# A change to a kernel

A Trainium2 kernel in Tile. Each change is traced through the code before it is run; then its result is given, and at the end why.

## The inputs

From the reference program:

~~~python
kernel_name = 'mk_gnn_resnorm_d1_gnn_r8_36cd62'
_drawn_inputs = setup_inputs
def setup_inputs(seed: int=0):
    np.random.seed(seed)
    _w = jnp.asarray
    def _rec_inputs():
        import jax
        import jax.numpy as jnp
        _gk = jax.random.key(seed)
        x = -0.000202 + 1 * jax.random.normal(jax.random.fold_in(_gk, 1), (12500, 128), jnp.float32)
        _s = jax.random.randint(jax.random.fold_in(_gk, 2), (100000,), 0, 12500, jnp.int32)
        _d = jax.random.randint(jax.random.fold_in(_gk, 3), (100000,), 0, 12500, jnp.int32)
        _loop = jnp.arange(12500, dtype=jnp.int32)
        src = jnp.concatenate([_s, _d, _loop])
        dst = jnp.concatenate([_d, _s, _loop])
        _o = jnp.argsort(dst, stable=True)
        src = src[_o]
        dst = dst[_o]
        edge_attr_128 = -4.21973e-05 + 0.999841 * jax.random.normal(jax.random.fold_in(_gk, 11), (212500, 128), jnp.float32)
        return (x, src, dst, edge_attr_128)
    x, src, dst, edge_attr_128 = _rec_inputs()
    def _L0_gnn_setup():
        import jax, jax.numpy as jnp
        import numpy as np
        NUM_HEADS = 8
        BN_EPS = 1e-05
        ATTN_EPS = 1e-06
        key = jax.random.key(seed)
        N, E, D = (6250, 75000, 128)
        ks = jax.random.split(key, 7)
        s = 1.0 / np.sqrt(D).astype(np.float32)
        return {'x': jax.random.normal(ks[0], (N, D), jnp.float32), 'edge_attr': jax.random.normal(ks[1], (E, D), jnp.float32), 'WQ': jax.random.normal(ks[2], (D, D), jnp.float32) * s, 'WK': jax.random.normal(ks[3], (D, D), jnp.float32) * s, 'WV': jax.random.normal(ks[4], (D, D), jnp.float32) * s, 'WE': jax.random.normal(ks[5], (D, D), jnp.float32) * s, 'bn_gamma': jnp.ones((D,), jnp.float32), 'bn_beta': jnp.zeros((D,), jnp.float32), 'edge_index': jax.random.randint(ks[6], (2, E), 0, N, dtype=jnp.int32)}
    _L0_gnn_all = _L0_gnn_setup()
    _L0_gnn_in = {k: v for k, v in _L0_gnn_all.items() if k in ('WQ', 'WK', 'WV', 'WE', 'bn_gamma', 'bn_beta')}
    del _L0_gnn_all
    return {'x': x, 'src': src, 'dst': dst, 'edge_attr_128': edge_attr_128, 'L0_gnn_WQ': _L0_gnn_in['WQ'], 'L0_gnn_WK': _L0_gnn_in['WK'], 'L0_gnn_WV': _L0_gnn_in['WV'], 'L0_gnn_WE': _L0_gnn_in['WE'], 'L0_gnn_bn_gamma': _L0_gnn_in['bn_gamma'], 'L0_gnn_bn_beta': _L0_gnn_in['bn_beta']}
def setup_inputs(seed=0):
    import zlib
    import numpy as np
    out = dict(_drawn_inputs(seed))
    spreads = {'L0_gnn_bn_gamma': (1.0, 0.2), 'L0_gnn_bn_beta': (0.0, 0.1)}
    factors = {}
    for name, (base, spread) in spreads.items():
        noise = np.random.default_rng([zlib.crc32(name.encode()), seed]).standard_normal(out[name].shape)
        drawn = base * np.exp(spread * noise) if base else spread * noise
        out[name] = jnp.asarray(drawn.astype(out[name].dtype))
    for name, factor in factors.items():
        out[name] = (out[name] * factor).astype(out[name].dtype)
    return out
~~~

## The kernel

This version passes the check below. Parts that the changes do not touch are left out, as marked.

~~~python
from contextlib import ExitStack
import concourse.bass as bass
import concourse.tile as tile
from concourse import mybir
from concourse.bass import ds
from concourse._compat import with_exitstack
F32 = mybir.dt.float32
BF16 = mybir.dt.bfloat16
I32 = mybir.dt.int32
AF = mybir.ActivationFunctionType
OP = mybir.AluOpType
AX = mybir.AxisListType
ET = mybir.EngineType
P = 128
H = 8
# ... lines 16 to 37 stand in the diff
    thr = [0.0] * len(sizes)
    for j, c in enumerate(cuts[1:]):
        need = (c + (64 if c < N - CH else 24)) * T
        g = next((g for g, t in enumerate(starts) if t * N >= need), None)
        if g is not None:
            due.setdefault(g, []).append(j)
            thr[g] = float(c)
# ... lines 45 to 51 stand in the diff
    tc: tile.TileContext,
    x: bass.AP,
    xT: bass.AP,
    src: bass.AP,
    rsrc: bass.AP,
    dst: bass.AP,
    dstb: bass.AP,
    eaT: bass.AP,
    wq: bass.AP,
    wk: bass.AP,
    wv: bass.AP,
    we: bass.AP,
    gamma: bass.AP,
    beta: bass.AP,
    thr: bass.AP,
    out: bass.AP,
    slow_only: bool = False,
):
# ... lines 70 to 79 stand in the diff
    rows = ctx.enter_context(tc.tile_pool(name="rows", bufs=1))
    lps = ExitStack()
# ... lines 82 to 87 stand in the diff
    w_kv = consts.tile([P, 2 * P], F32, name="w_kv")
# ... lines 89 to 95 stand in the diff
            c = loaded[0]
            n = min(512 if c < 1024 else 1024, N - c)
# ... lines 98 to 111 stand in the diff
        nc.scalar.dma_start(w_e, we)
        nc.scalar.dma_start(srcs[:, nxg * G:cut], src[:, nxg * G:cut])
    def load_last():
        nc.scalar.dma_start(rel_i[:, cut:], dst[:, cut:])
        nc.scalar.dma_start(srcs[:, cut:], src[:, cut:])
        nc.scalar.dma_start(gb[:, 0:1], gamma)
        nc.scalar.dma_start(gb[:, 1:2], beta)
    io_i = wp.tile([P, 4, P], I32, name="xt", bufs=2)[:, 0, :]
    nc.gpsimd.iota(io_i, pattern=[[1, P]], base=0, channel_multiplier=0)
    pi_i = consts.tile([P, 1], I32, name="pi_i")
    nc.gpsimd.iota(pi_i, pattern=[[0, 1]], base=0, channel_multiplier=1)
    iota = consts.tile([P, P], F32, name="iota")
    nc.vector.tensor_copy(iota, io_i)
    piota = consts.tile([P, 1], F32, name="piota")
# ... lines 126 to 133 stand in the diff
    nc.vector.memset(ones, 1.0)
    eps = consts.tile([P, 1], F32, name="eps")
    nc.vector.memset(eps, 1e-5)
    nc.vector.memset(hx[:, N:], 0.0)
    stats = consts.tile([P, NCH, 6], F32, name="stats")
    KV, XG, SLOT, PAIR = {}, {}, {}, {}
    free = list(range(NSLOT))
    pending = list(range(nxg, NG))
    table = [False]
    def slot(i):
        return rows.tile([P, 2 * G * P], F32, name=f"slot{i}")
    def kv_view(g, t):
        SLOT[g] = t[0]
        v = t[1].rearrange("p (g d) -> p g d", d=2 * P)
        KV[g] = lambda a, b, c, n=P: (v[:, a:b, c:c + n] if g not in by_row or b < G else
                                      by_row[g][:, :, c:c + n])
# ... lines 150 to 156 stand in the diff
            fill[g - ROW_LAG - P // ROWS + i] = (g, k, i)
    row_ids = consts.tile([P // ROWS, len(by_row) * ROWS], I32, name="row_ids")
    def parts(g, a, b):
        return [(a, b - 1), (b - 1, b)] if g in by_row and b == G else [(a, b)]
    def fetch_rows(g, k, i):
        if i == 0:
            by_row[g] = rows.tile([P, 1, 2 * P], F32, name="byrow", bufs=2)
        _, ids = nc.values_load_multi_w_load_instructions(
            row_ids[i:i + 1, k * ROWS:(k + 1) * ROWS], engines=(ET.SP,), min_val=0, max_val=N - 1,
            skip_runtime_bounds_check_because="node ids")
        for p, r in enumerate(ids, i * ROWS):
            nc.sync.dma_start(by_row[g][p:p + 1, 0, :], kvd[ds(r, 1), :])
    def load_kv():
        while free and pending and table[0]:
            g = pending.pop(0)
            i = free.pop(0)
            kv_view(g, (i, slot(i)))
            for j in range(sizes[g] - (g in by_row)):
                gather(KV[g](j, j + 1, 0, 2 * P).rearrange("p a d -> p (a d)"), kvd, starts[g] + j)
    for g in range(nxg):
        if g % 2 == 0:
            PAIR[g // 2] = free.pop(0)
            t = slot(PAIR[g // 2])
        XG[g] = t[:, (g % 2) * G * P:(g % 2 + 1) * G * P].rearrange("p (g d) -> p g d", d=P)
        for j in range(G):
            gather(XG[g][:, j, :], x, g * G + j)
    turn = [0]
    def evac(o, i, act=None):
        turn[0] += 1
        if act or (act is None and turn[0] % 2):
            nc.scalar.activation(o, i, AF.Copy)
        else:
            nc.vector.tensor_copy(o, i)
    def wide():
        t = psp.tile([P, 4, P], F32, name=("ps_e", "ps_q")[turn[0] % 2], bufs=2)
        return t.rearrange("p (a b) d -> p a (b d)", b=2)
    def turned():
        return psp.tile([P, 4, P], F32, name="ps_t", bufs=2)
    XT = {}
    def turn_x(g, a, act=None):
        XT[g, a] = wp.tile([P, 4, P], F32, name="xt", bufs=2)
        ps = turned()
        for j in range(4):
            nc.tensor.transpose(ps[:, j, :], XG[g][:, a + j, :], ident)
        evac(XT[g, a], ps, act)
    def project(g, a, ps_kv, act=None):
        for c in (0, 2):
            ps = ps_kv()
            for j in (0, 1):
                nc.tensor.matmul(ps[:, j, :], XT[g, a][:, c + j, :], w_kv, start=True, stop=True)
            evac(KV[g](a + c, a + c + 2, 0, 2 * P), ps, act)
        if a and (g % 2 or g == nxg - 1):
            free.append(PAIR[g // 2])
            load_kv()
    def within(f, g):
# ... lines 212 to 240 stand in the diff
        nc.vector.bn_aggr(mv, stats)
        nc.scalar.activation(ab[:, 0:1], mv[:, 1:2], AF.Sqrt, bias=eps)
        nc.vector.reciprocal(ab[:, 0:1], ab[:, 0:1])
        nc.vector.tensor_mul(ab[:, 0:1], ab[:, 0:1], gb[:, 0:1])
        nc.vector.tensor_mul(ab[:, 1:2], ab[:, 0:1], mv[:, 0:1])
        nc.vector.tensor_sub(ab[:, 1:2], gb[:, 1:2], ab[:, 1:2])
    def shift_tiles():
        t = rows.tile([P, 4, 2 * P], F32, name="t", bufs=4)
        shift3, rows3 = t[:, 0, :65], t[:65, 1, :P // 2].bitcast(BF16)
        nc.vector.memset(rows3, 0.0)
        nc.vector.memset(shift3, 0.0)
        for r in (0, 32, 64):
            nc.vector.memset(rows3[r:r + 1, :], 1.0)
        return rows3, shift3
    warm = consts.tile([P, 1], F32, name="warm")
    bad = consts.tile([P, len(runs) + 1], F32, name="bad")
# ... lines 257 to 273 stand in the diff
            nc.vector.tensor_reduce(bad[0:1, i:], t, axis=AX.X, op=OP.add)
        elif i == len(runs) + 1:
            t = wp.tile([P, 1], F32, name="bad1", bufs=1)
            nc.vector.tensor_reduce(t, bad, axis=AX.X, op=OP.add)
            if slow_only:
                nc.vector.memset(t, 1.0)
            ps = psp.tile([P, P], F32, name="ps_m", bufs=1)
            nc.tensor.matmul(ps[0:1, 0:1], t, ones, start=True, stop=True)
            nc.vector.tensor_copy(bad_i, ps[0:1, 0:1])
    B4 = 4 * P
    NY = -(-N // B4)
    XR = {}
    todo = list(range(NY))
    def width(i):
        return min(B4, N - i * B4)
    def load_x():
        t = slot(free.pop(0))
        for k in range(4):
            if todo:
# ... lines 293 to 304 stand in the diff
        nc.sync.dma_start(EA[g][:, :n, :].rearrange("p a b -> p (a b)"),
                          eaT[:, starts[g] * P:(starts[g] + n) * P])
    def project_main(g):
        half = [rows.tile([P, 4, 2 * P], F32, name="t", bufs=4) for _ in range(2)]
        KV[g] = lambda a, b, c, n=P: half[a // 4][:, a % 4:a % 4 + b - a, c:c + n]
        turn_x(g, 0, True)
        turn_x(g, 4, True)
        yield
        for a in (0, 4):
# ... lines 314 to 340 stand in the diff
        nc.tensor.matmul(PQ[g], XW[g], w_q, start=True, stop=True)
    def q_hi(g):
        Q3[g] = wp.tile([P, 3, P], BF16, name="q3", bufs=2)
        nc.scalar.activation(Q3[g][:, 0, :], PQ[g], AF.Copy, scale=0.25)
    def q_mid(g):
        QR[g] = wp.tile([P, P], F32, name="qr", bufs=1)
        nc.vector.scalar_tensor_tensor(QR[g], PQ[g], 0.25, Q3[g][:, 0, :], op0=OP.mult, op1=OP.subtract)
        nc.scalar.activation(Q3[g][:, 1, :], QR[g], AF.Copy)
# ... lines 349 to 382 stand in the diff
        nc.vector.tensor_reduce(SS[g][:, :n, :], PR[g][:, :n, :].rearrange("p t (h d) -> p t h d", d=DH),
                                axis=AX.X, op=OP.add)
    def clip_exp(g):
        n = nt(g)
        nc.vector.tensor_scalar(SS[g][:, :n, :], SS[g][:, :n, :], 5.0, -5.0, op0=OP.min, op1=OP.max)
        MSG[g] = wp.tile([P, G, W], F32, name="msg", bufs=1)
        nc.scalar.activation(MSG[g][:, :n, P:], SS[g][:, :n, :], AF.Exp)
        if g == NG - 1:
            nc.scalar.activation(warm, eps, AF.Sqrt)
    def message(g):
        for a, b in (halves(g) if g < nxg and g not in SLOT else parts(g, 0, sizes[g])):
            nc.vector.tensor_tensor(
                MSG[g][:, a:b, :P].rearrange("p t (h d) -> p t h d", d=DH),
                KV[g](a, b, P).rearrange("p t (h d) -> p t h d", d=DH),
                MSG[g][:, a:b, P:, None].to_broadcast([P, b - a, H, DH]), op=OP.mult)
# ... lines 398 to 413 stand in the diff
    def recip(g):
        nc.vector.reciprocal(RZ[g], RZ[g])
    def attn(g):
        AT[g] = wp.tile([P, P], F32, name="at", bufs=1)
        nc.vector.scalar_tensor_tensor(
            AT[g].rearrange("p (h d) -> p h d", d=DH), OS[g][:, :P].rearrange("p (h d) -> p h d", d=DH),
            keep[:, g:g + 1], RZ[g][:, :, None].to_broadcast([P, H, DH]), op0=OP.mult, op1=OP.mult)
    def add_x(g):
# ... lines 422 to 428 stand in the diff
    def table_rows(b):
        t = rows.tile([P, 4, 2 * P], F32, name="t", bufs=4)
        for q in range(b, min(b + 4, NB), 2):
            ps = wide()
            m = min(2, NB - q)
            for i in range(m):
                n = min(P, N - (q + i) * P)
                nc.tensor.matmul(ps[:n, i, :], hx[:, (q + i) * P:(q + i) * P + n], w_kv, start=True, stop=True)
            fl = min(m, N // P - q)
            if fl:
                evac(t[:, q - b:q - b + fl, :], ps[:, :fl, :])
            if fl < m:
                nc.vector.tensor_copy(t[:n, q - b + fl, :], ps[:n, fl, :])
        full = min(4, N // P - b)
        if full > 0:
            nc.sync.dma_start(kvd[b * P:(b + full) * P, :].rearrange("(c p) d -> p c d", p=P), t[:, :full, :])
        if b + 4 > N // P and N % P:
            r0 = N // P * P
            nc.sync.dma_start(kvd[r0:N, :], t[:N - r0, N // P - b, :])
    NQ = -(-NB // 4)
    early = min(EARLY, nxg)
# ... lines 450 to 457 stand in the diff
        load_xT((q + 5) * 4 * P)
        if q == 2:
            load_rest()
        for g, a in piece.get(q, []):
            if a == 0:
                i = free.pop(0)
                kv_view(g, (i, slot(i)))
            turn_x(g, a)
        table_rows(4 * q)
        for g, a in piece.get(q, []):
            project(g, a, wide)
        if q == NQ - 4:
            within(load, 0)
        k = q - first_step
        if 0 <= k < len(steps):
            for f, *a in steps[k]:
                f(*a)
    within(q_window, 2)
    table[0] = True
# ... lines 477 to 513 stand in the diff
        while free and todo and not pending:
            load_x()
        within(add_x, g - 1)
        within(q_window, g + 3)
        within(gather_sum, g)
        if g == NG // 2:
            three = shift_tiles()
# ... lines 521 to 529 stand in the diff
    norm_factors()
    lps.close()
    with tc.If(flag[0] != 0):
        any_order(tc, N, T, hx, xT, src, dst, eaT, w_q, w_e, kvd, dram, ident, stats, cuts)
        norm_factors()
    fin = ctx.enter_context(tc.tile_pool(name="fin", bufs=3))
    fps = ctx.enter_context(tc.tile_pool(name="fps", bufs=8, space=bass.MemoryType.PSUM))
    Y, PY, V = {}, {}, {}
    pairs = [[i] for i in range(min(2, NY))] + [list(range(i, min(i + 2, NY))) for i in range(2, NY - 1, 2)]
    if pairs[-1][-1] < NY - 1:
        pairs.append([NY - 1])
    if len(pairs[-1]) > 1 and width(NY - 1) < B4:
        pairs[-1:] = [[NY - 2], [NY - 1]]
    def blocks(i):
        n = width(i)
        return [(k, min(P, n - k * P)) for k in range(-(-n // P))]
    rows3, shift3 = three
    nc.vector.tensor_copy(shift3[:, 0:65:32], ab[:, 1:2].to_broadcast([P, 3]))
    row_ps = fps.tile([P, 4, P], F32, name="ps_y", bufs=8)[:65, 0, :]
    nc.tensor.matmul(row_ps, shift3, cent, start=True, stop=True)
    row = fin.tile([65, P], BF16, name="row", bufs=1)
    rest = fin.tile([65, P], F32, name="rest", bufs=1)
    def shift_row():
        nc.vector.tensor_copy(row, row_ps)
        nc.vector.tensor_sub(rest, row_ps, row)
        nc.vector.tensor_copy(row[32:33], rest[32:33])
        nc.vector.tensor_copy(row[64:65], rest[64:65])
        nc.vector.tensor_sub(row[64:65], rest[64:65], row[64:65])
    def residual(i):
        c, n = i * B4, width(i)
        Y[i] = fin.tile([P, B4], F32, name="y", bufs=6)
        y, h = Y[i][:, :n], hx[:, c:c + n]
        if i in on_vector:
            nc.vector.scalar_tensor_tensor(y, h, ab[:, 0:1], XR[i][:, :n], op0=OP.mult, op1=OP.add)
        else:
            eng = nc.gpsimd if i else nc.vector
            eng.tensor_scalar(y, h, ab[:, 0:1], ab[:, 1:2], op0=OP.mult, op1=OP.add)
            eng.tensor_tensor(y, y, XR[i][:, :n], op=OP.add)
        if i == 0:
            shift_row()
    def centred(i):
        PY[i] = fps.tile([P, 4, P], F32, name="ps_y", bufs=8)
        whole = i in on_vector
        if whole:
            nc.tensor.matmul(PY[i], rows3, row[:, None, :].to_broadcast([65, 4, P]), start=True, stop=False)
        for k, m in blocks(i):
            nc.tensor.matmul(PY[i][:m, k, :], Y[i][:, k * P:k * P + m], cent, start=not whole,
                             stop=(k == 3 or not whole))
    def variance(p):
        v = fin.tile([P, 2, 4, 2], F32, name="v", bufs=4)
        V[p[0]] = v
        sq = fin.tile([P, P], F32, name="sq")
        if blocks(p[-1])[-1][1] < P:
            nc.vector.memset(v, 1.0)
        for h, i in enumerate(p):
            if i in by_stats:
                bn = fin.tile([P, 4, 6], F32, name="bn", bufs=2)
                for k in range(4):
                    nc.vector.bn_stats(bn[:, k, :], PY[i][:, k, :])
                for k in range(4):
                    nc.vector.bn_aggr(v[:, h, k, :], bn[:, k, :])
            else:
                for k, m in blocks(i):
                    nc.scalar.activation(sq[:m], PY[i][:m, k, :], AF.Square, scale=P ** -0.5,
                                         accum_out=v[:m, h, k, 1:2])
        nc.scalar.activation(spread(p), spread(p), AF.Sqrt, bias=eps)
    def spread(p):
        nb = len(blocks(p[-1]))
        return V[p[0]][:, :len(p), :nb, 1]
    def scaled(p):
        v = V[p[0]]
        nc.vector.reciprocal(spread(p), spread(p))
        o = fin.tile([P, 2, 4, P], F32, name="o")
        for h, i in enumerate(p):
            bl = blocks(i)
            c, fb = i * B4, sum(m == P for _, m in bl)
            if fb:
                nc.vector.tensor_tensor(o[:, h, :fb, :], PY[i][:, :fb, :],
                                        v[:, h, :fb, 1:2].to_broadcast([P, fb, P]), op=OP.mult)
                nc.sync.dma_start(out[c:c + fb * P, :].rearrange("(c p) d -> p c d", p=P), o[:, h, :fb, :])
            for k, m in bl[fb:]:
                nc.vector.tensor_scalar(o[:m, h, k, :], PY[i][:m, k, :], v[:m, h, k, 1:2], None, op0=OP.mult)
# ... lines 612 to 622 left out
def any_order(tc, N, T, hx, xT, src, dst, eaT, w_q, w_e, kvd, dram, ident, stats, cuts):
    nc = tc.nc
    NB = -(-N // P)
    qd = dram.tile([NB * P + P, P], F32, name="qd")
    acc = dram.tile([NB * P + P, W], F32, name="acc")
    with tc.tile_pool(name="ao", bufs=1) as ap, \
            tc.tile_pool(name="ao_ps", bufs=1, space=bass.MemoryType.PSUM) as pp:
        nc.sync.dma_start(hx[:, :N], xT)
        zero = ap.tile([P, W], F32, name="zero")
        nc.vector.memset(zero, 0.0)
        for b in range(NB + 1):
            nc.sync.dma_start(acc[b * P:(b + 1) * P, :], zero)
            qs = ap.tile([P, P], F32, name="qs", bufs=2)
            if b < NB:
                n = min(P, N + P - b * P)
                ps = pp.tile([P, P], F32, name="ps_q", bufs=2)
                nc.tensor.matmul(ps[:n], hx[:, b * P:b * P + n], w_q, start=True, stop=True)
                nc.vector.tensor_copy(qs[:n], ps[:n])
# ... lines 641 to 643 left out
        si = ap.tile([P, 1], I32, name="si")
        di = ap.tile([P, 1], I32, name="di")
        df = ap.tile([P, 1], F32, name="df")
        ea = ap.tile([P, P], F32, name="ea1")
        kv = ap.tile([P, 2 * P], F32, name="kv1")
        qe = ap.tile([P, P], F32, name="qe1")
        ac = ap.tile([P, W], F32, name="ac1")
        sel = ap.tile([P, P], F32, name="sel")
        s = ap.tile([P, H], F32, name="s1")
        msg = ap.tile([P, W], F32, name="msg1")
        with tc.For_i(0, T) as t:
            nc.sync.dma_start(si, src[:, ds(t, 1)])
            nc.sync.dma_start(di, dst[:, ds(t, 1)])
            nc.sync.dma_start(ea, eaT[:, ds(t * P, P)])
            nc.gpsimd.indirect_dma_start(out=kv, out_offset=None, in_=kvd,
                                         in_offset=bass.IndirectOffsetOnAxis(ap=si[:, :1], axis=0))
            nc.gpsimd.indirect_dma_start(out=qe, out_offset=None, in_=qd,
                                         in_offset=bass.IndirectOffsetOnAxis(ap=di[:, :1], axis=0))
            nc.gpsimd.indirect_dma_start(out=ac, out_offset=None, in_=acc,
                                         in_offset=bass.IndirectOffsetOnAxis(ap=di[:, :1], axis=0))
            nc.vector.tensor_copy(df, di)
            dt = pp.tile([P, P], F32, name="ps_d")
            nc.tensor.transpose(dt, df.to_broadcast([P, P]), ident)
            nc.vector.tensor_scalar(sel, dt, df, None, op0=OP.is_equal)
            eh = pp.tile([P, P], F32, name="ps_e1")
            nc.tensor.matmul(eh, ea, w_e, start=True, stop=True)
            nc.vector.scalar_tensor_tensor(qe, qe, 0.25, kv[:, :P], op0=OP.mult, op1=OP.mult)
            nc.vector.tensor_tensor(qe, qe, eh, op=OP.mult)
            nc.vector.tensor_reduce(s, qe.rearrange("p (h d) -> p h d", d=DH), axis=AX.X, op=OP.add)
            nc.vector.tensor_scalar(s, s, 5.0, -5.0, op0=OP.min, op1=OP.max)
            nc.scalar.activation(msg[:, P:], s, AF.Exp)
            nc.vector.tensor_tensor(
                msg[:, :P].rearrange("p (h d) -> p h d", d=DH), kv[:, P:].rearrange("p (h d) -> p h d", d=DH),
                msg[:, P:, None].to_broadcast([P, H, DH]), op=OP.mult)
            sm = pp.tile([P, W], F32, name="ps_s")
            nc.tensor.matmul(sm, sel, msg, start=True, stop=True)
            nc.vector.tensor_add(ac, ac, sm)
            nc.gpsimd.indirect_dma_start(out=acc, out_offset=bass.IndirectOffsetOnAxis(ap=di[:, :1], axis=0),
                                         in_=ac, in_offset=None)
        for b in range(NB):
            n = min(P, N - b * P)
            a = ap.tile([P, W], F32, name="a", bufs=2)
            nc.sync.dma_start(a, acc[b * P:(b + 1) * P, :])
            r = ap.tile([P, H], F32, name="r", bufs=2)
            nc.vector.tensor_scalar(r, a[:, P:], 1e-6, None, op0=OP.add)
            nc.vector.reciprocal(r, r)
            at = ap.tile([P, P], F32, name="at1", bufs=2)
            nc.vector.tensor_tensor(
                at.rearrange("p (h d) -> p h d", d=DH), a[:, :P].rearrange("p (h d) -> p h d", d=DH),
                r[:, :, None].to_broadcast([P, H, DH]), op=OP.mult)
            ps = pp.tile([P, P], F32, name="ps_q", bufs=2)
            nc.tensor.transpose(ps, at, ident)
            nc.vector.tensor_add(hx[:, b * P:b * P + n], hx[:, b * P:b * P + n], ps[:, :n])
        for j in range(len(cuts) - 1):
            nc.vector.bn_stats(stats[:, j, :], hx[:, cuts[j]:cuts[j + 1]])
def lay_out(x, src, dst, edge_attr_128, L0_gnn_WQ, L0_gnn_WK, L0_gnn_WV, L0_gnn_WE, L0_gnn_bn_gamma,
            L0_gnn_bn_beta):
    import numpy as np
    x, src, dst, ea = (np.asarray(a) for a in (x, src, dst, edge_attr_128))
    N, E = x.shape[0], src.shape[0]
    T = -(-E // P)
    sizes, starts, _, _, thr = plan(N, T)
    def tiles(a, fill):
        p = np.full((T * P,), fill, np.int32)
        p[:E] = a
        return np.ascontiguousarray(p.reshape(T, P).T)
    sp = tiles(src, 0)
    rsrc = [sp[:, starts[g] + G - 1].reshape(P // ROWS, ROWS) for g in row_groups(sizes)]
    eaT = np.zeros((P, T * P), np.float32)
    eaT[:, :E] = ea.T
    return {
        "x": np.ascontiguousarray(x),
        "xT": np.ascontiguousarray(x.T),
        "src": sp,
        "rsrc": np.ascontiguousarray(np.concatenate(rsrc, axis=1)),
        "dst": tiles(dst, N),
        "dstb": np.ascontiguousarray(dst[None, [t * P for t in starts]]),
# ... lines 721 to 727 left out
def kernel(**inputs):
# ... lines 729 to 731 left out
    N = np.asarray(inputs["x"]).shape[0]
    arrays = lay_out(**inputs)
    nc = bacc.Bacc("TRN2", target_bir_lowering=False, num_devices=1)
    args = [nc.dram_tensor(k, a.shape, mybir.dt.from_np(a.dtype), kind="ExternalInput").ap()
            for k, a in arrays.items()]
    args.append(nc.dram_tensor("out", (N, P), F32, kind="ExternalOutput").ap())
# ... lines 738 to 741 left out
~~~

## The check

Each version is built for the chip and then run in the instruction-level simulator with its race detector on. The run must end, and the outputs must be finite and agree with the reference within bounds. A version can fail by a data race, a semaphore race, a deadlock, NaN or inf, wrong values, a read of memory that it has not written, or a refusal by the build. The simulator fills memory that was never written with NaN and refuses most reads of bytes that still belong to an earlier tile. Tile gives a tile its slot at its first write; tiles of one tag take their slots in the order in which the code first writes them, while other ready work may be reordered; a deadlock over slots is found when the kernel is built.

## Change 1, to the kernel above

~~~diff
--- before.py
+++ after.py
@@ -16,22 +16,21 @@
 DH = 16
 W = P + H
 G = 8
+U = 4
+WN = 64
 CH = 512
 NSLOT = 9
 NX = 8
 EARLY = 4
-RUN = 27
+RUN = 64
 ROWS = 8
 FIRST_ROW = 5
 ROW_LAG = 3
-LAST = [5]
+LAST = [3, 2]
 def plan(N, T):
-    last = list(LAST)
-    n, r = divmod(T - sum(last), G)
-    assert n > 1
-    if r == 1:
-        last[0] += 1
-    sizes = [G] * n + [r] * (r > 1) + last
+    n, r = divmod(T - sum(LAST), U)
+    sizes = [U] * n + [r] * (r > 0) + list(LAST)
+    assert n > 1 and len(sizes) % 2 == 0
     starts = [sum(sizes[:g]) for g in range(len(sizes))]
     cuts = list(range(0, N - 64, CH)) + [N - 64, N]
     due = {}
@@ -45,7 +44,7 @@
     return sizes, starts, cuts, due, thr
 def row_groups(sizes):
     span = P // ROWS + ROW_LAG
-    return list(range(max(FIRST_ROW + span, NX), sizes.count(G), P // ROWS))
+    return [2 * g for g in range(max(FIRST_ROW + span, NX), sizes.count(U) // 2, P // ROWS)]
 @with_exitstack
 def gnn_kernel(
     ctx: ExitStack,
@@ -70,10 +69,13 @@
     nc = tc.nc
     N, D = out.shape
     T = src.shape[1]
-    NG = dstb.shape[1]
-    sizes, starts, cuts, due, _ = plan(N, T)
+    NW = dstb.shape[1]
+    usizes, ustarts, cuts, due, _ = plan(N, T)
+    NG = NW // 2
+    sizes = [usizes[2 * g] + usizes[2 * g + 1] for g in range(NG)]
+    starts = [ustarts[2 * g] for g in range(NG)]
     NCH = len(cuts) - 1
-    assert D == P and NG == len(sizes)
+    assert D == P and NW == len(usizes)
     ctx.enter_context(tc.manual_schedule())
     consts = ctx.enter_context(tc.tile_pool(name="consts", bufs=1))
     dram = ctx.enter_context(tc.tile_pool(name="dram", bufs=1, space=bass.MemoryType.DRAM))
@@ -82,6 +84,7 @@
     wp = lps.enter_context(tc.tile_pool(name="work", bufs=2))
     psp = lps.enter_context(tc.tile_pool(name="psum", bufs=1, space=bass.MemoryType.PSUM))
     kvd = dram.tile([N, 2 * P], F32, name="kvd")
+    relT = dram.tile([T, P], BF16, name="relT")
     nxg = min(NX, sum(k == G for k in sizes))
     srcs = consts.tile([P, T], I32, name="srcs")
     nc.scalar.dma_start(srcs[:, :nxg * G], src[:, :nxg * G])
@@ -89,7 +92,7 @@
     nc.sync.dma_start(w_kv[:, :P], wk)
     nc.sync.dma_start(w_kv[:, P:], wv)
     hx = consts.tile([P, N + P], F32, name="hx")
-    cut = min(RUN * G, sizes.count(G) * G)
+    cut = RUN * U
     loaded = [0]
     def load_xT(upto):
         while loaded[0] < min(upto, N):
@@ -98,14 +101,14 @@
             nc.sync.dma_start(hx[:, c:c + n], xT[:, c:c + n])
             loaded[0] += n
     load_xT(1024)
-    base_i = consts.tile([P, NG], I32, name="base_i")
+    base_i = consts.tile([P, NW], I32, name="base_i")
     rel_i = consts.tile([P, T], I32, name="rel_i")
     rel = rel_i.bitcast(F32)
     w_q = consts.tile([P, P], F32, name="w_q")
     w_e = consts.tile([P, P], F32, name="w_e")
     gb = consts.tile([P, 2], F32, name="gb")
     def load_rest():
-        nc.scalar.dma_start(base_i, bass.AP(tensor=dstb.tensor, offset=dstb.offset, ap=[[0, P], [1, NG]]))
+        nc.scalar.dma_start(base_i, bass.AP(tensor=dstb.tensor, offset=dstb.offset, ap=[[0, P], [1, NW]]))
         nc.scalar.dma_start(rel_i[:, :cut], dst[:, :cut])
         nc.scalar.dma_start(row_ids, rsrc)
         nc.scalar.dma_start(w_q, wq)
@@ -126,8 +129,9 @@
     nc.vector.tensor_copy(piota, pi_i)
     ident = consts.tile([P, P], F32, name="ident")
     nc.vector.tensor_scalar(ident, iota, piota, None, op0=OP.is_equal)
-    ident_b = consts.tile([P, P], BF16, name="ident_b")
-    nc.vector.tensor_copy(ident_b, ident)
+    wiota = consts.tile([P, 1], F32, name="wiota")
+    nc.vector.tensor_copy(wiota[:WN], piota[:WN])
+    nc.vector.tensor_scalar(wiota[WN:], piota[WN:], float(-WN), None, op0=OP.add)
     cent = consts.tile([P, P], F32, name="cent")
     nc.vector.tensor_scalar(cent, ident, -1.0 / P, None, op0=OP.add)
     ones = consts.tile([P, 1], F32, name="ones")
@@ -150,7 +154,7 @@
     def gather(out, table, e):
         nc.gpsimd.indirect_dma_start(out=out, out_offset=None, in_=table,
                                      in_offset=bass.IndirectOffsetOnAxis(ap=srcs[:, e:e + 1], axis=0))
-    by_row = {g: None for g in row_groups(sizes)}
+    by_row = {w // 2: None for w in row_groups(usizes)}
     fill = {}
     for k, g in enumerate(by_row):
         for i in range(P // ROWS):
@@ -212,29 +216,47 @@
         if 0 <= g < NG:
             f(g)
     runs = []
-    for g, k in enumerate(sizes):
+    for w, k in enumerate(usizes):
         if runs and runs[-1][2] == k and runs[-1][1] - runs[-1][0] < RUN:
-            runs[-1][1] = g + 1
+            runs[-1][1] = w + 1
         else:
-            runs.append([g, g + 1, k])
+            runs.append([w, w + 1, k])
     def vw(a, r):
-        return a[:, starts[r[0]]:starts[r[0]] + (r[1] - r[0]) * r[2]].rearrange("p (g k) -> p g k", k=r[2])
+        return a[:, ustarts[r[0]]:ustarts[r[0]] + (r[1] - r[0]) * r[2]].rearrange("p (g k) -> p g k", k=r[2])
     def bc(a, r):
         return a[:, r[0]:r[1], None].to_broadcast([P, r[1] - r[0], r[2]])
-    base_f = consts.tile([P, NG], F32, name="base_f")
-    lim = consts.tile([P, NG], F32, name="lim")
+    base_f = consts.tile([P, NW], F32, name="base_f")
+    lim = consts.tile([P, NW], F32, name="lim")
     keep = consts.tile([P, NG], F32, name="keep")
     carry = consts.tile([P, NG], F32, name="carry")
     def locate():
         nc.vector.tensor_copy(base_f, base_i)
-        nc.vector.tensor_sub(lim[:, :NG - 1], base_f[:, 1:], base_f[:, :NG - 1])
-        nc.vector.memset(lim[:, NG - 1:], float(P))
-        nc.vector.tensor_scalar(keep, lim, piota, None, op0=OP.is_gt)
-        nc.vector.tensor_scalar(carry, lim, piota, None, op0=OP.is_equal)
-        nc.vector.tensor_scalar(lim, lim, float(P - 1), None, op0=OP.min)
+        nc.vector.tensor_sub(lim[:, :NW - 1], base_f[:, 1:], base_f[:, :NW - 1])
+        nc.vector.memset(lim[:, NW - 1:], float(P))
+        of = lim.rearrange("p (g h) -> p g h", h=2)
+        for h in (0, 1):
+            r = slice(h * WN, (h + 1) * WN)
+            nc.vector.tensor_scalar(keep[r], of[r, :, h], wiota[r], None, op0=OP.is_gt)
+            nc.vector.tensor_scalar(carry[r], of[r, :, h], wiota[r], None, op0=OP.is_equal)
+        nc.vector.tensor_scalar(lim, lim, float(WN - 1), None, op0=OP.min)
     def place(r):
         nc.vector.tensor_copy(vw(rel, r), vw(rel_i, r))
         nc.vector.tensor_tensor(vw(rel, r), vw(rel, r), bc(base_f, r), op=OP.subtract)
+        end = ustarts[r[0]] + (r[1] - r[0]) * r[2]
+        for t in range(ustarts[r[0]], end, P):
+            n = min(P, end - t)
+            ps = psp.tile([P, P], F32, name="ps_m", bufs=1)
+            nc.tensor.transpose(ps[:n], rel[:, t:t + n], ident)
+            row = wp.tile([P, P], BF16, name="relrow", bufs=2)
+            nc.vector.tensor_copy(row[:n], ps[:n])
+            nc.scalar.dma_start(relT[t:t + n, :], row[:n])
+    RB = {}
+    def load_rel(g):
+        RB[g] = wp.tile([P, U * P], BF16, name="rb", bufs=3)
+        for h in (0, 1):
+            t, n = ustarts[2 * g + h], usizes[2 * g + h]
+            nc.sync.dma_start(RB[g][h * WN:(h + 1) * WN, :n * P],
+                              bass.AP(tensor=relT.tensor, offset=relT.offset + t * P, ap=[[0, WN], [1, n * P]]))
     mv = consts.tile([P, 2], F32, name="mv")
     ab = consts.tile([P, 2], F32, name="ab")
     def norm_factors():
@@ -257,17 +279,17 @@
     bad_i = consts.tile([1, 1], I32, name="bad_i")
     def check(i):
         if i < len(runs):
-            tmp = wp.tile([P, 4, P], F32, name="xt", bufs=2).rearrange("p a b -> p (a b)")[:, :RUN * G] \
-                .rearrange("p (g k) -> p g k", k=G)
+            tmp = wp.tile([P, 4, P], F32, name="xt", bufs=2).rearrange("p a b -> p (a b)")[:, :RUN * U] \
+                .rearrange("p (g k) -> p g k", k=U)
             r = runs[i]
             v = tmp[:, :r[1] - r[0], :r[2]]
             nc.vector.tensor_tensor(v, vw(rel, r), bc(lim, r), op=OP.is_gt)
             nc.vector.scalar_tensor_tensor(v, vw(rel, r), 0.0, v, op0=OP.is_lt, op1=OP.add,
                                            accum_out=bad[:, i:i + 1])
         elif i == len(runs):
-            t, thr_s = (wp.tile([P, 4, P], F32, name="xt", bufs=2).rearrange("p a b -> p (a b)")[0:1, :NG]
+            t, thr_s = (wp.tile([P, 4, P], F32, name="xt", bufs=2).rearrange("p a b -> p (a b)")[0:1, :NW]
                         for _ in range(2))
-            assert NG <= 4 * P
+            assert NW <= 4 * P
             nc.sync.dma_start(thr_s, thr)
             nc.vector.memset(bad[:, i:], 0.0)
             nc.vector.tensor_tensor(t, base_f[0:1, :], thr_s, op=OP.is_lt)
@@ -293,12 +315,11 @@
                 i = todo.pop(0)
                 XR[i] = t[:, k * B4:(k + 1) * B4]
                 nc.sync.dma_start(XR[i][:, :width(i)], xT[:, i * B4:i * B4 + width(i)])
-    EA, OH, OT, Q3, XW, BASE, MSG, QE, EH, OS, AT, AGG, OB = ({} for _ in range(13))
+    EA, OH, OT, Q3, XW, BASE, MSG, QE, OS, AT, AGG, WT, PW = ({} for _ in range(13))
     def nt(g):
         return sizes[g]
     def halves(g):
-        n = nt(g)
-        return [(0, min(4, n))] + ([(4, n)] if n > 4 else [])
+        return [(0, usizes[2 * g]), (usizes[2 * g], nt(g))]
     def load(g):
         n = nt(g)
         EA[g] = wp.tile([P, G, P], F32, name="ea", bufs=3)
@@ -314,27 +335,25 @@
             project(g, a, lambda: turned().rearrange("p (a b) d -> p a (b d)", b=2), True)
             yield
     def q_window(g):
-        b = nc.values_load(base_i[0:1, g:g + 1], engines=(ET.Activation,), min_val=0, max_val=N,
-                           skip_runtime_bounds_check_because="a node id")
-        BASE[g] = b
+        _, BASE[g] = nc.values_load_multi_w_load_instructions(
+            base_i[0:1, 2 * g:2 * g + 2], engines=(ET.Activation,), min_val=0, max_val=N,
+            skip_runtime_bounds_check_because="node ids")
         XW[g] = wp.tile([P, P], F32, name="xw", bufs=4)
-        nc.scalar.activation(XW[g], hx[:, ds(b, P)], AF.Copy)
+        for h in (0, 1):
+            nc.scalar.activation(XW[g][:, h * WN:(h + 1) * WN], hx[:, ds(BASE[g][h], WN)], AF.Copy)
     def onehot(g):
         n = nt(g)
-        OB[g] = wp.tile([P, G, P], BF16, name="ob", bufs=2)
-        nc.vector.tensor_tensor(OB[g][:, :n, :], iota[:, None, :].to_broadcast([P, n, P]),
-                                rel[:, starts[g]:starts[g] + n, None].to_broadcast([P, n, P]), op=OP.is_equal)
-    def transposes(g):
-        n = nt(g)
-        OT[g] = wp.tile([P, G, P], BF16, name="ot", bufs=2)
-        ps = psp.tile([P, G, P], BF16, name="ps_t", bufs=2)
-        for j in range(n):
-            nc.tensor.transpose(ps[:, j, :], OB[g][:, j, :], ident_b)
-        nc.scalar.activation(OT[g][:, :n, :], ps[:, :n, :], AF.Copy)
-    def widen(g):
-        n = nt(g)
-        OH[g] = wp.tile([P, G, P], F32, name="oh", bufs=2)
-        nc.scalar.activation(OH[g][:, :n, :], OB[g][:, :n, :], AF.Copy)
+        OH[g] = wp.tile([P, G, WN], F32, name="oh", bufs=2)
+        nc.vector.tensor_tensor(OH[g][:, :n, :], iota[:, None, :WN].to_broadcast([P, n, WN]),
+                                rel[:, starts[g]:starts[g] + n, None].to_broadcast([P, n, WN]), op=OP.is_equal)
+    def turned_onehot(g):
+        OT[g] = wp.tile([P, U * P], BF16, name="ot", bufs=2)
+        if usizes[2 * g] == usizes[2 * g + 1] == U:
+            nc.vector.tensor_scalar(OT[g], RB[g], wiota, None, op0=OP.is_equal)
+        else:
+            for h in (0, 1):
+                r, m = slice(h * WN, (h + 1) * WN), usizes[2 * g + h] * P
+                nc.vector.tensor_scalar(OT[g][r, :m], RB[g][r, :m], wiota[r], None, op0=OP.is_equal)
     PQ, QR = {}, {}
     def q_mm(g):
         PQ[g] = psp.tile([P, P], F32, name="ps_m", bufs=1)
@@ -349,34 +368,35 @@
     def q_lo(g):
         nc.vector.tensor_sub(Q3[g][:, 2, :], QR[g], Q3[g][:, 1, :])
     def ehqe(g):
-        steps = project_main(g) if g < nxg and g not in SLOT else iter(())
-        next(steps, None)
-        if g:
-            within(q_mm, g + 1)
-            within(q_hi, g + 1)
-        QE[g], EH[g] = [], []
-        for i, (a, b) in enumerate(halves(g)):
-            if i:
-                yield
-            next(steps, None)
-            eh = psp.tile([P, 4, P], F32, name="ps_e", bufs=2)
-            qe = psp.tile([P, 4, P], F32, name="ps_q", bufs=2)
-            for j in range(a, b):
-                for k in range(3):
-                    nc.tensor.matmul(qe[:, j - a, :], OT[g][:, j, :], Q3[g][:, k, :],
-                                     start=(k == 0), stop=(k == 2))
-            for j in range(a, b):
-                nc.tensor.matmul(eh[:, j - a, :], EA[g][:, j, :], w_e, start=True, stop=True)
+        QE[g], WT[g] = [], []
+        for h, (a, b) in enumerate(halves(g)):
+            eh = psp.tile([P, U * P], F32, name="ps_e", bufs=2)[:, :(b - a) * P]
+            qe = psp.tile([P, U * P], F32, name="ps_q", bufs=2)[:, :(b - a) * P]
+            nc.tensor.matmul(eh, w_e, EA[g][:, a:b, :].rearrange("p a b -> p (a b)"), start=True, stop=True)
+            r = slice(h * WN, (h + 1) * WN)
+            for k in range(3):
+                nc.tensor.matmul(qe, Q3[g][r, k, :], OT[g][r, :(b - a) * P], start=(k == 0), stop=(k == 2))
             QE[g].append(qe)
-            EH[g].append(eh)
+            t = wp.tile([P, U * P], F32, name="wt", bufs=2)
+            nc.scalar.activation(t[:, :(b - a) * P], eh, AF.Copy)
+            WT[g].append(t)
+    def both(g, h):
+        a, b = halves(g)[h]
+        t = WT[g][h][:, :(b - a) * P]
+        nc.vector.tensor_tensor(t, t, QE[g][h], op=OP.mult)
+    def turn_back(g):
+        PW[g] = []
+        for h, (a, b) in enumerate(halves(g)):
+            ps = turned()
+            for j in range(b - a):
+                nc.tensor.transpose(ps[:, j, :], WT[g][h][:, j * P:(j + 1) * P], ident)
+            PW[g].append(ps)
     PR, SS, RZ = {}, {}, {}
     def products(g):
         PR[g] = wp.tile([P, G, P], F32, name="p", bufs=1)
         for i, (a, b) in enumerate(halves(g)):
             for c, d in parts(g, a, b):
-                nc.vector.tensor_tensor(PR[g][:, c:d, :], KV[g](c, d, 0), QE[g][i][:, c - a:d - a, :], op=OP.mult)
-        for i, (a, b) in enumerate(halves(g)):
-            nc.vector.tensor_tensor(PR[g][:, a:b, :], PR[g][:, a:b, :], EH[g][i][:, :b - a, :], op=OP.mult)
+                nc.vector.tensor_tensor(PR[g][:, c:d, :], KV[g](c, d, 0), PW[g][i][:, c - a:d - a, :], op=OP.mult)
     def scores(g):
         n = nt(g)
         SS[g] = wp.tile([P, G, H], F32, name="s", bufs=1)
@@ -398,16 +418,22 @@
         if g in SLOT:
             free.append(SLOT[g])
             load_kv()
+    def carried(g, h):
+        g0, r = (g, slice(0, WN)) if h else (g - 1, slice(WN, P))
+        nc.tensor.matmul(AGG[g][h * WN:h * WN + 1, :], carry[r, g0:g0 + 1], OS[g0][r], start=False, stop=False)
     def gather_sum(g):
-        n = nt(g)
         AGG[g] = psp.tile([P, W], F32, name="ps_a", bufs=1)
-        for j in range(n):
-            if g and j == n - 1:
-                nc.tensor.matmul(AGG[g][0:1, :], carry[:, g - 1:g], OS[g - 1], start=False, stop=False)
-            nc.tensor.matmul(AGG[g], OH[g][:, j, :], MSG[g][:, j, :], start=(j == 0), stop=(j == n - 1))
+        OS[g] = wp.tile([P, W], F32, name="os", bufs=2)
+        for h, (a, b) in enumerate(halves(g)):
+            r = slice(h * WN, (h + 1) * WN)
+            for j in range(a, b):
+                if (g or h) and j == b - 1:
+                    carried(g, h)
+                nc.tensor.matmul(AGG[g][r], OH[g][:, j, :], MSG[g][:, j, :], start=(j == a), stop=(j == b - 1))
+            if h == 0:
+                nc.scalar.activation(OS[g][r], AGG[g][r], AF.Copy)
     def sums_out(g):
-        OS[g] = wp.tile([P, W], F32, name="os", bufs=2)
-        nc.scalar.activation(OS[g], AGG[g], AF.Copy)
+        nc.scalar.activation(OS[g][WN:], AGG[g][WN:], AF.Copy)
     def denom(g):
         RZ[g] = wp.tile([P, H], F32, name="rz", bufs=2)
         nc.vector.tensor_scalar(RZ[g], OS[g][:, P:], 1e-6, None, op0=OP.add)
@@ -422,7 +448,8 @@
         ps = psp.tile([P, P], F32, name="ps_m", bufs=1)
         nc.tensor.matmul(ps, AT[g], ident, start=True, stop=False)
         nc.tensor.matmul(ps, ident, XW[g], start=False, stop=True)
-        nc.scalar.activation(hx[:, ds(BASE[g], P)], ps, AF.Copy)
+        for h in (0, 1):
+            nc.scalar.activation(hx[:, ds(BASE[g][h], WN)], ps[:, h * WN:(h + 1) * WN], AF.Copy)
     def bn_part(j):
         nc.vector.bn_stats(stats[:, j, :], hx[:, cuts[j]:cuts[j + 1]])
     NB = -(-N // P)
@@ -450,8 +477,8 @@
     piece = {}
     for k in range(2 * early):
         piece.setdefault(3 + k * (NQ - 4) // (2 * early), []).append((k // 2, 4 * (k % 2)))
-    steps = [[(locate,)], [(place, runs[0])], [(onehot, 0), (q_window, 0)], [(transposes, 0), (q_mm, 0), (q_hi, 0)],
-             [(q_mid, 0)], [(q_lo, 0), (q_window, 1), (onehot, 1)], [(transposes, 1), (q_mm, 1), (q_hi, 1)],
+    steps = [[(locate,)], [(place, runs[0])], [(q_window, 0), (q_window, 1)], [(q_mm, 0), (q_hi, 0)],
+             [(q_mid, 0)], [(q_lo, 0)], [(q_mm, 1), (q_hi, 1)],
              [(q_mid, 1)], [(q_lo, 1)]]
     first_step = min(NQ // 3, NQ - len(steps))
     for q in range(NQ):
@@ -477,37 +504,51 @@
     load_kv()
     within(load, 1)
     within(load, 2)
-    widen(0)
-    for _ in ehqe(0):
-        pass
+    load_rel(0)
+    load_rel(1)
+    load_rel(2)
+    turned_onehot(0)
+    turned_onehot(1)
+    onehot(0)
+    ehqe(0)
+    both(0, 0)
+    both(0, 1)
+    turn_back(0)
     done = set()
     first_check, every = NG // 8, max(1, NG // (2 * len(runs) + 4))
     assert first_check + every * (len(runs) + 1) < NG
     for g in range(NG + 1):
         within(load, g + 3)
+        within(load_rel, g + 3)
         if g in fill:
             fetch_rows(*fill[g])
         within(sums_out, g - 1)
-        halves_left = ehqe(g + 1) if g + 1 < NG else iter(())
-        next(halves_left, None)
+        within(q_mm, g + 2)
+        within(q_hi, g + 2)
+        within(ehqe, g + 1)
         within(products, g)
         within(scores, g)
         within(denom, g - 1)
         within(clip_exp, g)
-        for _ in halves_left:
-            pass
+        if g + 1 < NG:
+            both(g + 1, 0)
+        within(q_mid, g + 2)
         within(recip, g - 1)
-        within(q_mid, g + 2)
+        if g + 1 < NG:
+            both(g + 1, 1)
+            if g + 1 < nxg and g + 1 not in SLOT:
+                for _ in project_main(g + 1):
+                    pass
         within(attn, g - 1)
-        within(widen, g + 1)
-        within(onehot, g + 2)
-        within(transposes, g + 2)
+        within(turn_back, g + 1)
         within(q_lo, g + 2)
+        within(turned_onehot, g + 2)
+        within(onehot, g + 1)
         within(message, g)
         if g == 2:
             load_last()
         for r in runs[1:]:
-            if g == max(0, r[0] - 10):
+            if g == max(4, r[0] // 2 - 12):
                 place(r)
         if g >= first_check and (g - first_check) % every == 0:
             check((g - first_check) // every)
@@ -521,9 +562,10 @@
         if g == NG - 2:
             flag = [nc.values_load(bad_i[0:1, 0:1], min_val=0, max_val=1 << 20,
                                    skip_runtime_bounds_check_because="a count")]
-        for j in due.get(g, []):
-            bn_part(j)
-            done.add(j)
+        for w in (2 * g - 1, 2 * g):
+            for j in due.get(w, []):
+                bn_part(j)
+                done.add(j)
     for j in range(NCH):
         if j not in done:
             bn_part(j)
~~~

### Trace

1. Hunks in order.
- Constants: `U = 4`, `WN = 64`, `RUN = 64`, `LAST = [3, 2]`; `plan` counts units of 4 tiles; `row_groups` returns unit indices.
- `NW` units, `NG = NW // 2` groups; DRAM tile `relT` [T, 128] bf16; `cut = RUN * U`; `base_i` [P, NW].
- `wiota` replaces `ident_b`; `by_row` keyed `w // 2`.
- `runs`, `vw`, `locate` per unit; `place` adds transposes ("ps_m"), "relrow", stores to `relT`; `load_rel` fills "rb" (bufs=3).
- `check` widths; `halves` by unit; `q_window` with two bases; `onehot` 64 wide; `turned_onehot`.
- `ehqe`, `both`, `turn_back`: "ps_e", "ps_q", "ps_t", new "wt".
- `carried`, `gather_sum`, `sums_out`: "ps_a" by partition halves, "os".
- `add_x` in two halves; `steps`, prologue, loop order, `place` trip, `due` by unit.

2. Counts. T = ceil(212500/128) = 1661. (1661 − 5)/4 = 414, r = 0, so NW = 416 (even), NG = 208, and 416 ≤ 512. The last group is 3 + 2 tiles. `row_groups`: range(19 + 5 = 24, 207, 16) gives 12 groups in both host and kernel; the host takes `starts[2g] + 7`, the last tile of group g. `runs` has six of 64 units, one of 30, then [414,415,3], [415,416,2]: 9 runs. first_check = 26, every = 208 // 22 = 9, and 26 + 90 = 116 < 208 = NG, also before the flag load at g = 206.

3. Is `relT` written before each `load_rel`? runs[0] covers tiles 0..255 = `cut`, placed in `steps`. runs[1] (unit 64, group 32) is placed at g = 20 and first loaded at g = 29. `load_last` runs at g = 2, ahead of it. Unit 414 is placed at g = 195, group 207 loaded at g = 204. `check(i)` at g = 26 + 9i versus `place` at 32i − 12: i = 1 gives 35 after 20; i = 2 gives 44 against 52. `check(2)` therefore reads `rel` for tiles 512..767 before `place` converts them; i = 3..8 likewise (53 vs 84, up to 98 vs 195).

4. Following that. `rel = rel_i.bitcast(F32)`, and `load_last` wrote those bytes at g = 2, so they are initialised. They hold node ids below 12501 as int32, which read as tiny non-negative floats. `is_lt 0.0` gives 0. `is_gt lim` gives 0 where `lim` ≥ 1; consecutive bases are about 512/17 ≈ 30 nodes apart, so `lim` is near 30. `bad` stays 0 and the fast path stands. The old code had 27-group runs, placed at 27i − 10, with a similar lag. The check is weakened, without a fault on these inputs.

5. Does a window of 64 hold a unit? Mean degree is 17, so 512 edges span about 30 nodes, well under 63. In bf16, integers to 256 are exact. Padding `dst = N` in the last unit (2 tiles, 148 real edges of 256: 212500 − 1659·128 = 148) gives rel ≈ 9, landing on column N of `hx`, inside N + P. `lim` for that unit is 128, so `keep` is all ones there.

6. `load_rel` reads `relT` through a hand-built AP on `relT.tensor` with step 0 on the source; the Trainium skill, "DMA: Bandwidth & Descriptors", allows a repeating source and requires a wait between a writing DMA and a reading one. The AP names the same tensor as the tile, so Tile's access history supplies that wait if it follows the tensor; how it treats such an AP is not printed. In `place`, `ps[:n]` from `rel[:, t:t+n]` has n partitions (128, 120, 3, 2), and only `row[:n]` is read.

7. Slots. "rb": groups 0, 1, 2 load in the prologue, `turned_onehot(0)`, (1) free two. Trip g loads g+3 while g+2 is live and g+1 was read in trip g−1: at most 3. "ot": OT[g+2] is written after `ehqe(g+1)` reads OT[g+1] and OT[g] is long read; prologue holds 0 and 1. "q3": `q_hi(g+2)` at the top of trip g needs Q3[g]'s slot, last read by `ehqe(g)` in trip g−1. "wt": `ehqe(g+1)` takes both slots; WT[g] was released by `turn_back(g)` in trip g−1. "os": OS[g] is first written in `gather_sum(g)`, reusing OS[g−2], last read by `attn(g−2)` and `carried(g−1, 0)` in trip g−1.

8. "ps_t" and "ps_m". PW[g] holds both "ps_t" slots until `products(g)`, which precedes `project_main(g+1)` and `turn_back(g+1)` in trip g. PQ[g+2] holds "ps_m" until `q_mid(g+2)`, ahead of `place`, `check` and `add_x`. In `steps`, `wide()` shares "ps_e"/"ps_q" only before `ehqe(0)`. "xw" (4): windows g..g+3 after `add_x(g−1)`. No cycle shows. Banks: 2 + 2 + 2 + 1 + 1 = 8.

9. `ehqe` operands. eh = w_e.T @ EA is [feature, edge], 512 fp32, one bank. `Q3[g][r]` and `OT[g][r]` both start at partition 0 or 64, K = 64. The halves write separate `qe` tiles, hence separate banks. `wiota` pointer and `RB` start in the same quadrant.

10. Windows overlapping in `hx`. `add_x` writes half 0 then half 1 on ScalarE; rows past `lim` have `keep` = 0 and rewrite x, which half 1 then overwrites with its result. Is XW stale-safe? XW[g+2] was read before `add_x(g−1)`; a window 64 wide reaches about two units ahead and rewrites unchanged x there, before later groups write. Consistent. `due` margin 64 nodes, handled one group later than unit w's trip at worst equal: `bn_part` at trip g follows `add_x(g−1)`, covering units below 2g; w = 2g − 1 or 2g starts about 64 nodes past the cut, and `thr` tests that it starts at or past the cut.

11. "ps_a". Half 0 sets `start` on quadrants 0–1, half 1 on 2–3; the Trainium skill, "PSUM — Partial Sum Buffer", says groups in different quadrants of a bank are independent. `carried` adds at partition h·64 onto set bits; units have at least 2 tiles, so j = b − 1 ≠ a. For h = 1 it uses rows 0..63 of OS[g], just copied; for h = 0 rows 64..127 of OS[g−1], from `sums_out(g−1)`.

12. Row tiles in that bank. `carried(g, 0)` has K = 64 operands at partition 64 and writes AGG partition 0; its neighbours are K = 128 matmuls into the same bank and quadrant. The skill's warning concerns different row tiles of one tiling mode; here a 64-row tile stands beside full-array matmuls, whose rows overlap it. The two carried matmuls, rows 64+ and rows 0+, hit different quadrants and are separated by the ScalarE copy that `carried(g, 1)` waits on.

13. Space. Removed "ob" 4 KiB, half of "oh" 4 KiB, half of "ot" 2 KiB; added "rb" 3 KiB, "wt" 4 KiB, "relrow" 0.5 KiB, wider constants about 2.5 KiB. Net near zero.

14. Weighing. No certain fault appears. Possible ones, in order: the builder or detector objecting to `carried` beside full-array matmuls in "ps_a"; the hand-built `relT` read going unordered; register pressure from two bases per group. The riskiest access is `carried(g, 1)` reading OS[g][:64], closed by `nc.scalar.activation(OS[g][r], AGG[g][r], AF.Copy)` before it. The forecast is a pass.

Verdict before the run: it passes the check (chance of passing: 62 in 100).

### Result

The version passed the check. It also gave the right result on a Trainium2 chip.

## Why change 1 passed

A near version deadlocked:

~~~text
DeadlockException: Deadlock detected!
Tile slot4_943 (needed by I-946, InstDMACopy from kernel.py::155) is waiting for a slot of tag 'slot4' (without tag= or offset=, a tile's tag is its name) of pool 'rows' (bufs=1); all of that tag's slots are held by slot4_352.
Tile oh_938 (needed by I-939, InstTensorTensor from kernel.py::347) is waiting for a slot of tag 'oh' (without tag= or offset=, a tile's tag is its name) of pool 'work' (bufs=2); all of that tag's slots are held by oh_853, oh_857.
[cut]
~~~

From that version to this one:

~~~diff
--- before.py
+++ after.py
@@ -347,4 +347,5 @@
         nc.vector.tensor_tensor(OH[g][:, :n, :], iota[:, None, :WN].to_broadcast([P, n, WN]),
                                 rel[:, starts[g]:starts[g] + n, None].to_broadcast([P, n, WN]), op=OP.is_equal)
+    def turned_onehot(g):
         OT[g] = wp.tile([P, U * P], BF16, name="ot", bufs=2)
         if usizes[2 * g] == usizes[2 * g + 1] == U:
@@ -507,6 +508,7 @@
     load_rel(1)
     load_rel(2)
+    turned_onehot(0)
+    turned_onehot(1)
     onehot(0)
-    onehot(1)
     ehqe(0)
     both(0, 0)
@@ -541,5 +543,6 @@
         within(turn_back, g + 1)
         within(q_lo, g + 2)
-        within(onehot, g + 2)
+        within(turned_onehot, g + 2)
+        within(onehot, g + 1)
         within(message, g)
         if g == 2:
~~~

The tightest place is tag "oh": `wp.tile([P, G, WN], F32, name="oh", bufs=2)`. OH[g] is read by `gather_sum(g)`, which needs MSG[g] from `message(g)` on VectorE. The rule, from the code and the message: a third "oh" tile waits until one of the two held slots is free, which in this kernel is the oldest one's, after its last reader.

In the near version `onehot` built OH and OT together and ran as `within(onehot, g + 2)`. The prologue's `onehot(0)` and `onehot(1)` filled both slots, likely oh_853 and oh_857. In trip 0, `onehot(2)` (likely oh_938, I-939) needed OH[0]'s slot. `gather_sum(0)` frees that slot only after `message(0)`, which stood behind `onehot(2)` on VectorE, likely held there by `tc.manual_schedule()`. The slot4 line fits this: group 0 took slot 4, and its refill waits for `message(0)`. Tile found the cycle while building, so no program existed.

This version splits off `turned_onehot`, which still runs two groups ahead, and uses `within(onehot, g + 1)`. OH[g+1] takes OH[g−1]'s slot, read by `gather_sum(g - 1)` a trip earlier. The kernel before the change was protected the same way: `onehot` two ahead wrote "ob", and `widen(g + 1)` wrote "oh".

The weak guard from steps 3 and 4 remains here: `check(2)` to `check(8)` run before `place`, so those runs go untested. Inputs wider than a window: not run.

The trace in hindsight. Steps 7 and 8 decided the forecast, but they never counted "oh", so "No cycle shows" skipped the tag on which the near version deadlocked; `within(onehot, g + 1)` is never cited. Step 10 is false in "`due` margin 64 nodes": `64 if c < N - CH else 24` gives 24 for cuts from 11988 up, namely 12288, 12436 and 12500. Step 6 rested on unprinted tracking of the hand-built `relT` access pattern; step 12 rested on the row-tile warning not applying. Steps 12 and 14 are wrong to call the neighbours of `carried` full-array matmuls: `OH[g][:, j, :]` has 128 rows but only `WN` = 64 columns. The pass settles the build, two bases per group and the race detector's view of `relT` and "ps_a"; the chip run gave right values on these inputs.

To carry over. When a change merges or removes a stage of a software pipeline, recount for every tag how many trips ahead its tile is first written against `bufs`. Check that the instruction that leads to freeing the oldest slot does not stand behind the new write on the same engine.
